# A change to a kernel

A Trainium2 kernel in raw Bass. Each change is traced through the code before it is run; then its result is given, and at the end why.

## The kernel

This version passes the check below. Parts that the changes do not touch are left out, as marked.

~~~python
from contextlib import ExitStack
import concourse.bass as bass
import numpy as np
from concourse import mybir
F32 = mybir.dt.float32
U32 = mybir.dt.uint32
BF16 = mybir.dt.bfloat16
ALU = mybir.AluOpType
ACT = mybir.ActivationFunctionType
AX = mybir.AxisListType
P = 128
S = 256
E = 128
H = 16
D = E // H
TT = S // P
NEAR = 3
# ... lines 18 to 21 left out
SLOT_T = 256
# ... lines 23 to 26 left out
EDGE = PAIRS
# ... lines 28 to 30 left out
MAXROW = PROD + len(Q_PARTS) * D
ROWS = MAXROW + 3
# ... lines 33 to 64 left out
def program(nc, x, W_q, b_q, W_k, b_k, W_v, b_v, W_o, b_o, rel_k, rel_v, gate_w, gate_b,
            w1, b1, w2, b2, c, out):
    NB = x.shape[0]
    NT = NB * TT
    CH = 4
    NCH = NT // CH
    RS = float(D) ** -0.5
    x_t = x.rearrange("b (t p) e -> p (b t) e", p=P)
    out_t = out.rearrange("b (t p) e -> p (b t) e", p=P)
    with ExitStack() as ctx:
        def sb(name, shape, dt=F32):
            return ctx.enter_context(nc.sbuf_tensor(name, shape, dt))
# ... lines 77 to 81 left out
        ident = sb("ident", [P, P])
        ident_bf = sb("ident_bf", [P, P], BF16)
        wqkv = sb("wqkv", [P, 3 * E])
        wo = sb("wo", [P, E])
# ... lines 86 to 95 left out
        with ExitStack() as c0:
# ... lines 97 to 131 left out
            ps_t = [c0.enter_context(nc.psum_tensor(f"ps_t{i}", [P, CH * P], F32)) for i in range(2)]
            ps_g = [c0.enter_context(nc.psum_tensor(f"ps_g{i}", [NEXP, CH * P], F32)) for i in range(2)]
            ps_l = c0.enter_context(nc.psum_tensor("ps_l", [P, NT, NEXP], F32))
# ... lines 135 to 159 left out
            with nc.Block() as block:
# ... lines 161 to 302 left out
                def _(pe):
                    pe.sem_inc(tr_done, 2)
                    pe.wait_ge(wt_in, WT)
                    def turn(k, u):
                        pe.wait_ge(xn_done, k * 2 * CH + (u + 1) * CH)
                        pe.wait_ge(xT_done, k * 2 + (u + 1))
                        for t in range(CH):
                            last = nc.tensor.transpose(ps_t[u % 2][:, t * P:(t + 1) * P], xn_chunk[u % 2][:, t, :], ident[:])
# ... lines 311 to 315 left out
                    def turn_back(k, u):
                        pe.wait_ge(gT_done, k * 2 + (u + 1))
                        for t in range(CH):
                            last = nc.tensor.matmul(ps_l[:, bass.ds(k * 2 * CH + (u * CH + t), 1), :].rearrange("p a e -> p (a e)"),
# ... lines 320 to 379 left out
def attention(nc, ctx, NB, RS, xnT, attn_all, wqkv, wo, ident, ident_bf, bo_row, b_q, b_k, b_v, rel_k, rel_v, c,
              xn_dram, xd, pos_all, dest_all, pad_out):
    def sb(name, shape, dt=F32):
        return ctx.enter_context(nc.sbuf_tensor(name, shape, dt))
    def sem(name):
        return ctx.enter_context(nc.semaphore(name))
    def bank(name, n=1):
        return ctx.enter_context(nc.psum_tensor(name, [P, n * 512], F32))
    HH = H // 2
    NP = len(Q_PARTS)
    q_st = [sb(f"q_st{i}", [P, H, S], BF16) for i in range(2)]
    k_st = [sb(f"k_st{i}", [P, H, S], BF16) for i in range(2)]
    w_turn = sb("w_turn", [P, 2, E])
    xb = [sb(f"xb{i}", [P, S]) for i in range(2)]
    qk32 = sb("qk32", [P, 2, S])
    rem = sb("rem", [P, 2, S])
    parts = [sb(f"parts{i}", [P, 2, NP, S], BF16) for i in range(2)]
    parts_dram = [nc.dram_tensor(f"parts_dram{i}", [2, NP, P, S], BF16, kind="Internal").ap() for i in range(2)]
    tok_a = [sb(f"tok_a{i}", [P, TT, 3 * E]) for i in range(2)]
    tok_b = [sb(f"tok_b{i}", [P, TT, 2 * E]) for i in range(2)]
    near_kv = [sb(f"near_kv{i}", [P, TT, NEAR, 2 * E]) for i in range(2)]
    v_aug = [sb(f"v_aug{i}", [P, TT, H, 32]) for i in range(2)]
    prod = sb("prod", [P, TT, NEAR, E])
    pv_near = sb("pv_near", [P, TT, NEAR, E])
    s_near = sb("s_near", [P, TT, NEAR, H])
    near_top = sb("near_top", [P, TT, H])
    far_top = sb("far_top", [P, TT, H])
    row_max = sb("row_max", [P, TT, H])
    neg_res = [sb(f"neg_res{i}", [P, TT, HH]) for i in range(2)]
    max_parts = sb("max_parts", [P, 2, TT, 3, HH], BF16)
    max_T = [sb(f"max_T{i}", [3 * HH, S], BF16) for i in range(2)]
    near_diff = sb("near_diff", [P, TT, NEAR, H])
    p_near = [sb(f"p_near{i}", [P, TT, NEAR, H]) for i in range(2)]
    num_near = [sb(f"num_near{i}", [P, TT, E]) for i in range(2)]
    den_near = [sb(f"den_near{i}", [P, TT, H]) for i in range(2)]
    probs = [sb(f"probs{i}", [P, 1024]) for i in range(6)]
    ctx_T = sb("ctx_T", [P, 4, S])
# ... lines 417 to 423 stand in the diff
    rk_all = sb("rk_all", [P, NEAR, D])
    rv_all = sb("rv_all", [P, NEAR, D])
    b_rows = sb("b_rows", [P, 3 * E])
    bias_a = sb("bias_a", [P, 3 * E])
    bias_b = sb("bias_b", [P, 2 * E])
    bias_c = sb("bias_c", [P, 2 * E])
    ps_max = bank("ps_max", 2)
    ps_exp = bank("ps_exp", 2)
    ps_ctx = bank("ps_ctx", 2)
    X0 = bank("ps_x0")
    X1 = bank("ps_x1")
    stage = sb("stage", [P, TOPK, TT, E + 1])
    stage_pos = sb("stage_pos", [P, TT, TOPK], U32)
# ... lines 437 to 439 left out
    scattered = sem("scattered")
# ... lines 441 to 446 left out
    part_a = sem("part_a")
    part_p = sem("part_p")
    stack_in = [[sem(f"stack_in{v}{h}") for h in range(2)] for v in range(2)]
    parts_out = [sem(f"parts_out{v}") for v in range(2)]
    tok_ps = sem("tok_ps")
    tok_ev = sem("tok_ev")
    shift_in = [sem(f"shift_in{v}") for v in range(2)]
    vaug_done = sem("vaug_done")
    prod_done = sem("prod_done")
    sn_done = sem("sn_done")
    max_ps = sem("max_ps")
    max_rd = sem("max_rd")
    mrow = sem("mrow")
    diff_done = sem("diff_done")
    mT_ps = sem("mT_ps")
    mT_cp = sem("mT_cp")
    mrow_in = [sem(f"mrow_in{h}") for h in range(2)]
    p_done = sem("p_done")
    pvn_done = sem("pvn_done")
    nn_done = sem("nn_done")
    exp_ps = sem("exp_ps")
# ... lines 468 to 470 left out
    cx_ps = sem("cx_ps")
    nd = sem("nd")
    fin = sem("fin")
    oT_ps = sem("oT_ps")
    oT_cp = sem("oT_cp")
    o_ps = sem("o_ps")
    o_done = sem("o_done")
    MAX_STEPS = [(1, 0), (1, 1), (0, 0), (1, 2), (1, 3), (0, 1)]
    EXP_STEPS = [(0, 0), (0, 1), (1, 0), (0, 2), (0, 3), (1, 1)]
    NS = len(MAX_STEPS)
    NCST = 6 + 1 + 6 + 5
    hd = "p (h d) -> p h d"
# ... lines 483 to 496 stand in the diff
        def _(sp):
            def cst(dst, src):
                sp.dma_start(dst, src, allow_slow_non_contiguous=True).then_inc(cst_in, 16)
            for i in range(2):
                cst(q_st[i][0:PROD, :, :], c["c_stair_q"][:, None, :].to_broadcast([PROD, H, S]))
                cst(k_st[i][0:PROD, :, :], c["c_stair_k"][:, None, :].to_broadcast([PROD, H, S]))
                cst(k_st[i][MAXROW:ROWS, :, :], c["c_ones"][:, None, :].to_broadcast([3, H, S]))
            cst(near_mask[:], c["c_near"])
            for a in range(2):
                rows, cols = slice(a * P // 2, (a + 1) * P // 2), slice(a * E // 2, (a + 1) * E // 2)
                cst(bias_col[rows, 0:1], b_q[cols].rearrange("(h d o) -> d h o", d=D, o=1))
                cst(bias_col[rows, 1:2], b_k[cols].rearrange("(h d o) -> d h o", d=D, o=1))
                cst(bias_col[rows, 2:3], rel_k[0, :].rearrange("(d h o) -> d h o", h=1, o=1).to_broadcast([D, HH, 1]))
            cst(b_rows[:, 0:E], b_q[None, :].to_broadcast([P, E]))
            cst(b_rows[:, E:2 * E], b_k[None, :].to_broadcast([P, E]))
            cst(b_rows[:, 2 * E:], b_v[None, :].to_broadcast([P, E]))
            cst(rk_all[:], rel_k[None, 0:NEAR, :].to_broadcast([P, NEAR, D]))
            cst(rv_all[:], rel_v[None, 0:NEAR, :].to_broadcast([P, NEAR, D]))
            def stack(half, v):
                hs = slice(half * HH, (half + 1) * HH)
                rows = slice(half * P // 2, (half + 1) * P // 2)
                for w, st in enumerate((q_st[v], k_st[v])):
                    src = parts_dram[v][w, :, rows, :].rearrange("c (d h) q -> c d (h q)", d=D)
                    sp.dma_start(st[PROD:MAXROW, hs, :].rearrange("r h q -> r (h q)"), src).then_inc(stack_in[v][half], 16)
# ... lines 521 to 527 stand in the diff
                    n, v, hn = at(k)
                    sp.wait_ge(mT_cp, n * 2 + half + 1)
                    sp.dma_start(q_st[v][MAXROW:ROWS, half * HH:(half + 1) * HH, :], max_T[half][:]).then_inc(mrow_in[half], 16)
                if on[0]:
                    rows_of_max(0, 1)
                if on[2]:
                    n, v, hn = at(2)
                    sp.wait_ge(part_p, n * 3 + 3)
                    if on[0]:
                        for half in range(2):
# ... lines 538 to 562 stand in the diff
        def _(pool):
            for i in range(2):
                nc.gpsimd.memset(near_kv[i][:], 0.0).then_inc(zeroed, 1)
                nc.gpsimd.memset(v_aug[i][:], 0.0).then_inc(zeroed, 1)
            pool.wait_ge(zeroed, 4)
            for i in range(2):
                nc.gpsimd.memset(v_aug[i][:, :, :, D:D + 1], 1.0).then_inc(zeroed, 1)
# ... lines 570 to 575 stand in the diff
                    for s in range(TOPK):
                        nc.gpsimd.tensor_copy(stage[:, s, :, E].bitcast(U32), dest_all[:, s, bass.ds(b * TT, TT)]).then_inc(tagged, 1)
                    nc.gpsimd.tensor_copy(stage_pos[:], pos_all[:, bass.ds(b * TT, TT), :]).then_inc(tagged, 1)
                    pool.wait_ge(staged, b * 32 + 32)
                    pool.wait_ge(tagged, b * 3 + 3)
                    pool.sem_inc(stage_ready, 1)
                    for s in range(TOPK):
# ... lines 583 to 615 stand in the diff
        def _(act):
            act.wait_ge(bias_done, 12)
            act.wait_ge(zeroed, 6)
            def body(at, on):
                b, u, hb = at(0)
                def step(s):
                    act.wait_ge(exp_ps, b * NS + s + 1)
                    if on[-1]:
                        act.wait_ge(ctx_ps, b * 2 - (1 if s < 3 else 0))
                    nc.scalar.activation(probs[s][:], ps_exp[:], ACT.Exp, scale=RS).then_inc(exp_done, 1)
                def qk():
                    n, v, hn = at(2)
                    act.wait_ge(qk_ps, n + 1)
                    if on[1]:
                        act.wait_ge(part_p, n * 3)
                    nc.scalar.activation(qk32[:, 0, :], X0[:, 0:S], ACT.Identity, bias=bias_col[:, 0:1]).then_inc(qk_cp, 1)
                    nc.scalar.activation(qk32[:, 1, :], X0[:, S:2 * S], ACT.Identity, bias=bias_col[:, 3:4]).then_inc(qk_cp, 1)
                    act.wait_ge(qk_cp, n * 2 + 2)
                    if on[0]:
                        act.wait_ge(parts_out[v], hn * 16)
                    for w, slots in ((0, slice(0, 3)), (1, slice(1, 6, 2))):
                        nc.scalar.activation(parts[v][:, w, slots, :], qk32[:, w, None, :].to_broadcast([P, 3, S]),
                                             ACT.Copy).then_inc(part_a, 1)
                def qk2():
                    n, v, hn = at(2)
                    act.wait_ge(part_p, n * 3 + 1)
                    for w, slots in ((0, slice(3, 5)), (1, slice(2, 5, 2))):
                        nc.scalar.activation(parts[v][:, w, slots, :], rem[:, w, None, :].to_broadcast([P, 2, S]),
                                             ACT.Copy).then_inc(part_a, 1)
                def vaug():
                    n, v, hn = at(1)
                    act.wait_ge(tok_ev, n * 6 + 6)
                    if on[-1]:
                        act.wait_ge(ctx_ps, b * 2)
                    nc.scalar.activation(v_aug[v][:, :, :, 0:D], tok_a[v][:, :, 2 * E:].rearrange("p t (h d) -> p t h d", d=D),
                                         ACT.Copy).then_inc(vaug_done, 1)
                def ctx_copy(k, half):
                    n, v, hn = at(k)
                    act.wait_ge(ctx_ps, n * 2 + half + 1)
                    if half == 0 and on[-1]:
                        act.wait_ge(cx_ps, b * 2)
                    nc.scalar.activation(ctx_T[:, 2 * half:2 * half + 2, :], ps_ctx[:, half * 512:(half + 1) * 512],
                                         ACT.Copy).then_inc(ctx_cp, 1)
                def max_copy(k, half):
                    n, v, hn = at(k)
# ... lines 661 to 689 stand in the diff
                        ctx_copy(0, 0)
            pipeline(act, body)
        @block.vector
        def _(dve):
            dve.wait_ge(cst_in, 16 * NCST)
            nc.vector.tensor_tensor(bias_col[:, 3:4], bias_col[:, 1:2], bias_col[:, 2:3], ALU.add).then_inc(bias_done, 1)
            nc.vector.tensor_copy(bias_a[:, 0:E], b_rows[:, 0:E]).then_inc(bias_done, 1)
            for dst, first, entry in ((bias_a, E, 0), (bias_b, 0, 1), (bias_c, 0, 2)):
                for w, tab in ((0, rk_all), (1, rv_all)):
                    nc.vector.tensor_tensor(dst[:, first + w * E:first + (w + 1) * E].rearrange(hd, d=D),
                                            b_rows[:, (1 + w) * E:(2 + w) * E].rearrange(hd, d=D),
                                            tab[:, entry, None, :].to_broadcast([P, H, D]), ALU.add).then_inc(bias_done, 1)
            for w in range(2):
                for a in range(2):
                    cols = slice(a * E // 2, (a + 1) * E // 2)
                    nc.vector.tensor_copy(w_turn[:, w, cols].rearrange("p (d h) -> p d h", d=D),
                                          wqkv[:, w * E + a * E // 2:w * E + (a + 1) * E // 2]
                                          .rearrange("p (h d) -> p d h", d=D)).then_inc(bias_done, 1)
            dve.wait_ge(bias_done, 12)
            dve.wait_ge(zeroed, 6)
            nc.vector.tensor_copy(xb[0][:], xnT[:, 0:S]).then_inc(xb_done, 1)
            def body(at, on):
                b, u, hb = at(0)
                def tok(t):
                    n, v, hn = at(2)
                    dve.wait_ge(tok_ps, n * 2 + t + 1)
                    if t == 0 and on[0]:
                        dve.wait_ge(shift_in[v], hn * 64)
                        dve.wait_ge(pvn_done, b + 1)
                        dve.wait_ge(vaug_done, b + 1)
                    nc.vector.tensor_tensor(tok_a[v][:, t, :], X1[:, 0:3 * E], bias_a[:], ALU.add).then_inc(tok_ev, 1)
                    nc.vector.tensor_tensor(tok_b[v][:, t, :], X1[:, E:3 * E], bias_b[:], ALU.add).then_inc(tok_ev, 1)
                    nc.vector.tensor_tensor(near_kv[v][:, t, 0, :], X1[:, E:3 * E], bias_c[:], ALU.add).then_inc(tok_ev, 1)
                def max_step(s):
                    n, v, hn = at(1)
                    t, g = MAX_STEPS[s]
                    dve.wait_ge(max_ps, n * NS + s + 1)
                    w = 4 if t == 1 else 8
                    nc.vector.tensor_reduce(far_top[:, t, w * g:w * g + w], ps_max[:].rearrange("p (h k) -> p h k", h=w),
                                            AX.X, ALU.max).then_inc(max_rd, 1)
                def near_scores():
                    n, v, hn = at(1)
                    dve.wait_ge(prod_done, n + 1)
                    nc.vector.tensor_reduce(s_near[:], prod[:].rearrange("p t n (h d) -> p (t n) h d", d=D),
                                            AX.X, ALU.add).then_inc(sn_done, 1)
                    dve.wait_ge(sn_done, n * 3 + 1)
                    flat = s_near[:].rearrange("p t n h -> p (t n h)")
                    nc.vector.tensor_tensor(flat, flat, near_mask[:], ALU.add).then_inc(sn_done, 1)
# ... lines 738 to 826 stand in the diff
            pe.wait_ge(bias_done, 12)
            pe.wait_ge(zeroed, 6)
            def body(at, on):
                b, u, hb = at(0)
                def qk_proj():
                    n, v, hn = at(2)
                    pe.wait_ge(xb_done, n + 1)
                    if on[-2]:
                        pe.wait_ge(nd, b * 4 - 4)
                    elif on[1]:
                        pe.wait_ge(qk_cp, n * 2)
                    nc.tensor.matmul(X0[:, 0:S], w_turn[:, 0, :], xb[v][:], start=True, stop=True, skip_group_check=True)
                    nc.tensor.matmul(X0[:, S:], w_turn[:, 1, :], xb[v][:], start=True, stop=True,
# ... lines 840 to 855 stand in the diff
                    n, v, hn = at(1)
                    t, g = MAX_STEPS[s]
                    if s % 3 == 0:
                        pe.wait_ge(stack_in[v][s // 3], hn * NSTK + NSTK)
                    if s > 0 or on[0]:
                        pe.wait_ge(max_rd, n * NS + s)
                    q, k = q_st[v], k_st[v]
                    if t == 1:
                        for i in range(4):
                            nc.tensor.matmul(ps_max[:, i * S + P:(i + 1) * S], q[0:MAXROW, 4 * g + i, P:],
                                             k[0:MAXROW, 4 * g + i, P:], start=True, stop=True, skip_group_check=True)
                        for i in range(4):
                            last = nc.tensor.matmul(ps_max[:, i * S:i * S + P], q[EDGE:MAXROW, 4 * g + i, P:],
                                                    k[EDGE:MAXROW, 4 * g + i, 0:P], start=True, stop=True, skip_group_check=True)
                    else:
                        for i in range(8):
                            last = nc.tensor.matmul(ps_max[:, i * P:(i + 1) * P], q[0:MAXROW, 8 * g + i, 0:P],
                                                    k[0:MAXROW, 8 * g + i, 0:P], start=True, stop=True, skip_group_check=True)
                    last.then_inc(max_ps, 1)
                def exp_step(s):
# ... lines 876 to 878 left out
                    if s > 0 or on[-1]:
                        pe.wait_ge(exp_done, b * NS + s)
                    q, k = q_st[u], k_st[u]
                    if t == 0:
# ... lines 883 to 885 left out
                        for i in range(4):
                            last = nc.tensor.matmul(ps_exp[:, i * S + P:(i + 1) * S], k[EDGE:ROWS, 4 * g + i, 0:P],
                                                    q[EDGE:ROWS, 4 * g + i, P:], start=True, stop=True, skip_group_check=True)
                    else:
                        for i in range(8):
                            last = nc.tensor.matmul(ps_exp[:, i * P:(i + 1) * P], k[0:ROWS, 8 * g + i, P:],
                                                    q[0:ROWS, 8 * g + i, P:], start=True, stop=True, skip_group_check=True)
                    last.then_inc(exp_ps, 1)
                def pv(k, s):
                    n, v, hn = at(k)
# ... lines 896 to 900 left out
                    pe.wait_ge(exp_done, n * NS + s + 1)
                    for i in range(4 if t == 0 else 8):
                        h = 4 * g + i if t == 0 else 8 * g + i
                        gg, row = h // 4, 32 * (h % 4)
                        if t == 0:
                            last = nc.tensor.matmul(ps_ctx[row:row + 32, gg * S:(gg + 1) * S], v_aug[v][:, 0, h, :],
                                                    probs[s][:, i * S:(i + 1) * S], start=(gg % 2 == 0), stop=False,
                                                    skip_group_check=True)
                        else:
                            last = nc.tensor.matmul(ps_ctx[row:row + 32, gg * S + P:(gg + 1) * S], v_aug[v][:, 1, h, :],
                                                    probs[s][:, i * P:(i + 1) * P], start=False, stop=True,
                                                    skip_group_check=True)
                    if s % 3 == 2:
                        last.then_inc(ctx_ps, 1)
                def ctx_turn(t):
                    n, v, hn = at(-1)
                    if t == 0:
                        pe.wait_ge(ctx_cp, n * 2 + 2)
                        if on[2]:
                            pe.wait_ge(qk_cp, b * 2 + 6)
                        elif on[-2]:
# ... lines 922 to 959 stand in the diff
                    if on[1]:
                        max_step(s)
                    if on[0]:
                        exp_step(s)
                    if s == 0:
                        if on[-1]:
                            pv(-1, NS - 1)
                        if on[0]:
                            max_turn(0, 1)
                        if on[2]:
# ... lines 970 to 984 stand in the diff
            pipeline(pe, body)
def experts(nc, ctx, NT, x_t, attn_all, tile_expert, ident, b1_sb, w1, w2, b2, xd, out_t):
    def sb(name, shape, dt=F32):
        return ctx.enter_context(nc.sbuf_tensor(name, shape, dt))
    def sem(name):
        return ctx.enter_context(nc.semaphore(name))
    def bank(name):
# ... lines 992 to 1029 left out
    fin = sem("fin_out")
    out_done = sem("out_done")
    def pipeline(eng, body):
        def one(i, q, u, known):
            body(lambda k: (i + k, (u + k) % 4, q + (u + k) // 4), lambda k: known is None or 0 <= known + k < NTILE)
# ... lines 1035 to 1041 left out
    with nc.Block() as block:
# ... lines 1043 to 1081 left out
        def _(pe):
            def body(at, on):
                if on(2):
# ... lines 1085 to 1088 left out
                    for t in range(TS):
                        last = nc.tensor.transpose(ps_x[u % 2][:, t * P:(t + 1) * P], slots[u][:, t, 0:E], ident[:])
# ... lines 1091 to 1203 left out
~~~

## The check

Each version is built for the chip and then run in the instruction-level simulator with its race detector on. The run must end, and the outputs must be finite and agree with the reference within bounds. A version can fail by a data race, a semaphore race, a deadlock, NaN or inf, wrong values, a read of memory that it has not written, or a refusal by the build. The simulator fills memory that was never written with NaN and refuses most reads of bytes that still belong to an earlier tile.

## Change 1, to the kernel above

~~~diff
--- before.py
+++ after.py
@@ -417,7 +417,7 @@
     num = sb("num", [P, TT, E])
     den = sb("den", [P, TT, H])
     rden = sb("rden", [P, TT, H])
-    o_tok = sb("o_tok", [P, TT, E])
+    o_tok = [sb(f"o_tok{i}", [P, TT, E]) for i in range(2)]
     o_T = sb("o_T", [P, S])
     near_mask = sb("near_mask", [P, TT * NEAR * H])
     bias_col = sb("bias_col", [P, 4])
@@ -483,14 +483,13 @@
     def pipeline(eng, body):
         def one(b, hb, u, known):
             body(lambda k: (b + k, (u + k) % 2, hb + (u + k) // 2),
-                 {k: known is None or 0 <= known + k < NB for k in range(-2, 4)})
-        for b in range(-2, 2):
+                 {k: known is None or 0 <= known + k < NB for k in range(-3, 4)})
+        for b in range(-2, 4):
             one(b, b // 2, b % 2, b)
-        if NB > 6:
-            with eng.Fori(0, (NB - 6) // 2) as j:
-                for u in range(2):
-                    one(j * 2 + (2 + u), j + 1, u, None)
-        for b in range(max(NB - 4, 2), NB + 2):
+        with eng.Fori(2, (NB - 4) // 2) as j:
+            for u in range(2):
+                one(j * 2 + u, j, u, None)
+        for b in range(NB - 4, NB + 2):
             one(b, b // 2, b % 2, b)
     with nc.Block() as block:
         @block.sync
@@ -521,7 +520,6 @@
             def load_stage(n):
                 for s in range(TOPK):
                     sp.dma_start(stage[:, s, :, 0:E], xn_dram[:, bass.ds(n * TT, TT), :]).then_inc(staged, 16)
-            load_stage(0)
             def body(at, on):
                 b, u, hb = at(0)
                 def rows_of_max(k, half):
@@ -538,25 +536,26 @@
                             sp.wait_ge(stack_in[v][half], hn * 2 * 16)
                     sp.dma_start(parts_dram[v].rearrange("w c p q -> p (w c) q"),
                                  parts[v][:].rearrange("p w c q -> p (w c) q")).then_inc(parts_out[v], 16)
-                    for half in range(2):
-                        if on[0]:
-                            sp.wait_ge(exp_ps, b * NS + 3 * (half + 1))
-                        if half == 0:
-                            sp.wait_ge(parts_out[v], hn * 16 + 16)
-                        stack(half, v)
-                        if half == 0:
-                            sp.wait_ge(tok_ev, n * 6 + 6)
-                            a, kb, nr = tok_a[v], tok_b[v], near_kv[v]
-                            for dst, src in ((nr[2:P, :, 2, :], a[0:P - 2, :, E:]), (nr[0:2, 1, 2, :], a[P - 2:P, 0, E:]),
-                                             (nr[1:P, :, 1, :], kb[0:P - 1, :, :]), (nr[0:1, 1, 1, :], kb[P - 1:P, 0, :])):
-                                sp.dma_start(dst, src).then_inc(shift_in[v], 16)
-                            if on[1]:
-                                rows_of_max(1, 0)
-                elif on[1]:
+                    sp.wait_ge(tok_ev, n * 6 + 6)
+                    a, kb, nr = tok_a[v], tok_b[v], near_kv[v]
+                    for dst, src in ((nr[2:P, :, 2, :], a[0:P - 2, :, E:]), (nr[0:2, 1, 2, :], a[P - 2:P, 0, E:]),
+                                     (nr[1:P, :, 1, :], kb[0:P - 1, :, :]), (nr[0:1, 1, 1, :], kb[P - 1:P, 0, :])):
+                        sp.dma_start(dst, src).then_inc(shift_in[v], 16)
+                    if on[0]:
+                        sp.wait_ge(exp_ps, b * NS + 3)
+                    sp.wait_ge(parts_out[v], hn * 16 + 16)
+                    stack(0, v)
+                if on[1]:
                     rows_of_max(1, 0)
-                if on[0] and on[1]:
-                    sp.wait_ge(scattered, b * 64 + 64)
-                    load_stage(at(1)[0])
+                if on[0]:
+                    if on[-1]:
+                        sp.wait_ge(scattered, b * 64)
+                    load_stage(b)
+                if on[2]:
+                    n, v, hn = at(2)
+                    if on[0]:
+                        sp.wait_ge(exp_ps, b * NS + 6)
+                    stack(1, v)
             pipeline(sp, body)
         NSTK = 2 * 16
         @block.gpsimd
@@ -570,6 +569,35 @@
             pool.wait_ge(pad_out, PADS * 16)
             def body(at, on):
                 b, u, hb = at(0)
+                if on[1]:
+                    n, v, hn = at(1)
+                    pool.wait_ge(shift_in[v], hn * 64 + 64)
+                    if on[0]:
+                        pool.wait_ge(sn_done, b * 3 + 1)
+                    for t in range(TT):
+                        last = nc.gpsimd.tensor_tensor(prod[:, t, :, :], near_kv[v][:, t, :, 0:E],
+                                                       tok_a[v][:, t, None, 0:E].to_broadcast([P, NEAR, E]), ALU.mult)
+                    last.then_inc(prod_done, 1)
+                if on[2]:
+                    n, v, hn = at(2)
+                    pool.wait_ge(part_a, n * 4 + 2)
+                    nc.gpsimd.tensor_tensor(rem[:], qk32[:], parts[v][:, :, 1, :], ALU.subtract).then_inc(part_p, 1)
+                if on[0]:
+                    pool.wait_ge(p_done, b + 1)
+                    if on[-1]:
+                        pool.wait_ge(nn_done, b * 2)
+                    for t in range(TT):
+                        for n in range(NEAR):
+                            last = nc.gpsimd.tensor_tensor(pv_near[:, t, n, :].rearrange(hd, d=D),
+                                                           near_kv[u][:, t, n, E:].rearrange(hd, d=D),
+                                                           p_near[u][:, t, n, :, None].to_broadcast([P, H, D]), ALU.mult)
+                    last.then_inc(pvn_done, 1)
+                if on[2]:
+                    n, v, hn = at(2)
+                    q, k = parts[v][:, 0, :, :], parts[v][:, 1, :, :]
+                    pool.wait_ge(part_a, n * 4 + 4)
+                    nc.gpsimd.tensor_tensor(q[:, 5, :], rem[:, 0, :], q[:, 4, :], ALU.subtract).then_inc(part_p, 1)
+                    nc.gpsimd.tensor_tensor(k[:, 0, :], rem[:, 1, :], k[:, 4, :], ALU.subtract).then_inc(part_p, 1)
                 if on[0]:
                     if on[-1]:
                         pool.wait_ge(scattered, b * 64)
@@ -583,33 +611,6 @@
                         for t in range(TT):
                             nc.gpsimd.indirect_dma_start(xd, bass.IndirectOffsetOnAxis(ap=stage_pos[:, t, s:s + 1], axis=0),
                                                          stage[:, s, t, :], None).then_inc(scattered, 16)
-                if on[1]:
-                    n, v, hn = at(1)
-                    pool.wait_ge(shift_in[v], hn * 64 + 64)
-                    if on[0]:
-                        pool.wait_ge(sn_done, b * 3 + 1)
-                    for t in range(TT):
-                        last = nc.gpsimd.tensor_tensor(prod[:, t, :, :], near_kv[v][:, t, :, 0:E],
-                                                       tok_a[v][:, t, None, 0:E].to_broadcast([P, NEAR, E]), ALU.mult)
-                    last.then_inc(prod_done, 1)
-                if on[0]:
-                    pool.wait_ge(p_done, b + 1)
-                    if on[-1]:
-                        pool.wait_ge(nn_done, b * 2)
-                    for t in range(TT):
-                        for n in range(NEAR):
-                            last = nc.gpsimd.tensor_tensor(pv_near[:, t, n, :].rearrange(hd, d=D),
-                                                           near_kv[u][:, t, n, E:].rearrange(hd, d=D),
-                                                           p_near[u][:, t, n, :, None].to_broadcast([P, H, D]), ALU.mult)
-                    last.then_inc(pvn_done, 1)
-                if on[2]:
-                    n, v, hn = at(2)
-                    q, k = parts[v][:, 0, :, :], parts[v][:, 1, :, :]
-                    pool.wait_ge(part_a, n * 4 + 2)
-                    nc.gpsimd.tensor_tensor(rem[:], qk32[:], parts[v][:, :, 1, :], ALU.subtract).then_inc(part_p, 1)
-                    pool.wait_ge(part_a, n * 4 + 4)
-                    nc.gpsimd.tensor_tensor(q[:, 5, :], rem[:, 0, :], q[:, 4, :], ALU.subtract).then_inc(part_p, 1)
-                    nc.gpsimd.tensor_tensor(k[:, 0, :], rem[:, 1, :], k[:, 4, :], ALU.subtract).then_inc(part_p, 1)
             pipeline(pool, body)
             pool.wait_ge(scattered, NB * 64)
         @block.scalar
@@ -661,29 +662,28 @@
                     act.wait_ge(mT_ps, n * 2 + half + 1)
                     if on[k - 1]:
                         act.wait_ge(mrow_in[half], n * 16)
-                    nc.scalar.activation(max_T[half][:], X1[0:3 * HH, 0:S // 2].bitcast(BF16), ACT.Copy).then_inc(mT_cp, 1)
-                if on[0]:
-                    act.wait_ge(diff_done, b + 1)
-                    nc.scalar.activation(p_near[u][:], near_diff[:], ACT.Exp, scale=RS).then_inc(p_done, 1)
+                    nc.scalar.activation(max_T[half][:], X1[0:3 * HH, 3 * E:].bitcast(BF16), ACT.Copy).then_inc(mT_cp, 1)
                 for s in range(NS):
                     if on[0]:
                         step(s)
                     if s == 0:
                         if on[0]:
                             max_copy(0, 1)
+                        if on[-1]:
+                            ctx_copy(-1, 1)
+                        if on[0]:
+                            act.wait_ge(diff_done, b + 1)
+                            nc.scalar.activation(p_near[u][:], near_diff[:], ACT.Exp, scale=RS).then_inc(p_done, 1)
                         if on[2]:
                             qk()
-                        if on[-1]:
-                            ctx_copy(-1, 1)
-                    if s == 1:
-                        if on[1]:
-                            vaug()
-                        if on[2]:
-                            qk2()
-                    if s == 2 and on[-2]:
+                    if s == 1 and on[1]:
+                        vaug()
+                    if s == 2 and on[2]:
+                        qk2()
+                    if s == 3 and on[-2]:
                         n, v, hn = at(-2)
                         act.wait_ge(oT_ps, n + 1)
-                        nc.scalar.activation(o_T[:], X1[:, 0:S], ACT.Copy).then_inc(oT_cp, 1)
+                        nc.scalar.activation(o_T[:], X0[:, 0:S], ACT.Copy).then_inc(oT_cp, 1)
                     if s == 4 and on[1]:
                         max_copy(1, 0)
                     if s == 5 and on[0]:
@@ -738,89 +738,122 @@
                     dve.wait_ge(sn_done, n * 3 + 2)
                     nc.vector.tensor_reduce(near_top[:], s_near[:].rearrange("p t n h -> p t h n"),
                                             AX.X, ALU.max).then_inc(sn_done, 1)
-                def row_max_half(half):
+                def row_max_step(half, step):
                     n, v, hn = at(1)
                     first = n * 12 + half * 6
                     hs = slice(half * HH, (half + 1) * HH)
                     m = row_max[:, :, hs]
                     mp = [max_parts[:, half, :, i, :] for i in range(3)]
-                    dve.wait_ge(max_rd, n * NS + 3 * half + 3)
-                    dve.wait_ge(sn_done, n * 3 + 3)
-                    nc.vector.tensor_tensor(m, far_top[:, :, hs], near_top[:, :, hs], ALU.max).then_inc(mrow, 1)
-                    dve.wait_ge(mrow, first + 1)
-                    if on[0]:
-                        dve.wait_ge(mT_ps, n * 2 - 1 + half)
-                    nc.vector.tensor_scalar(mp[0], m, -1.0, None, ALU.mult).then_inc(mrow, 1)
-                    dve.wait_ge(mrow, first + 2)
-                    nc.vector.scalar_tensor_tensor(neg_res[0][:], m, -1.0, mp[0], ALU.mult, ALU.subtract).then_inc(mrow, 1)
-                    dve.wait_ge(mrow, first + 3)
-                    nc.vector.tensor_copy(mp[1], neg_res[0][:]).then_inc(mrow, 1)
-                    dve.wait_ge(mrow, first + 4)
-                    nc.vector.tensor_tensor(neg_res[1][:], neg_res[0][:], mp[1], ALU.subtract).then_inc(mrow, 1)
-                    dve.wait_ge(mrow, first + 5)
-                    nc.vector.tensor_copy(mp[2], neg_res[1][:]).then_inc(mrow, 1)
-                def near_sums():
-                    dve.wait_ge(p_done, b + 1)
-                    nc.vector.tensor_reduce(den_near[u][:], p_near[u][:].rearrange("p t n h -> p t h n"),
-                                            AX.X, ALU.add).then_inc(nn_done, 1)
-                    dve.wait_ge(pvn_done, b + 1)
-                    nc.vector.tensor_reduce(num_near[u][:], pv_near[:].rearrange("p t n e -> p t e n"),
-                                            AX.X, ALU.add).then_inc(nn_done, 1)
-                def out_tile(t):
+                    if step == 0:
+                        dve.wait_ge(max_rd, n * NS + 3 * half + 3)
+                        dve.wait_ge(sn_done, n * 3 + 3)
+                        nc.vector.tensor_tensor(m, far_top[:, :, hs], near_top[:, :, hs], ALU.max).then_inc(mrow, 1)
+                        return
+                    dve.wait_ge(mrow, first + step)
+                    if step == 1:
+                        if on[0]:
+                            dve.wait_ge(mT_ps, n * 2 - 1 + half)
+                        nc.vector.tensor_scalar(mp[0], m, -1.0, None, ALU.mult).then_inc(mrow, 1)
+                    elif step == 2:
+                        nc.vector.scalar_tensor_tensor(neg_res[0][:], m, -1.0, mp[0], ALU.mult, ALU.subtract).then_inc(mrow, 1)
+                    elif step == 3:
+                        nc.vector.tensor_copy(mp[1], neg_res[0][:]).then_inc(mrow, 1)
+                    elif step == 4:
+                        nc.vector.tensor_tensor(neg_res[1][:], neg_res[0][:], mp[1], ALU.subtract).then_inc(mrow, 1)
+                    else:
+                        nc.vector.tensor_copy(mp[2], neg_res[1][:]).then_inc(mrow, 1)
+                def near_sum(w):
+                    if w == 0:
+                        dve.wait_ge(p_done, b + 1)
+                        nc.vector.tensor_reduce(den_near[u][:], p_near[u][:].rearrange("p t n h -> p t h n"),
+                                                AX.X, ALU.add).then_inc(nn_done, 1)
+                    else:
+                        dve.wait_ge(pvn_done, b + 1)
+                        nc.vector.tensor_reduce(num_near[u][:], pv_near[:].rearrange("p t n e -> p t e n"),
+                                                AX.X, ALU.add).then_inc(nn_done, 1)
+                def out_step(t, step):
                     n, v, hn = at(-1)
-                    dve.wait_ge(cx_ps, n * 2 + t + 1)
-                    if t == 0:
-                        dve.wait_ge(nn_done, n * 2 + 2)
                     acc = X0[:].rearrange("p (h r) -> p h r", r=32)
-                    nc.vector.tensor_tensor(den[:, t, :], acc[:, :, D], den_near[v][:, t, :], ALU.add).then_inc(nd, 1)
-                    nc.vector.tensor_tensor(num[:, t, :].rearrange(hd, d=D), acc[:, :, 0:D],
-                                            num_near[v][:, t, :].rearrange(hd, d=D), ALU.add).then_inc(nd, 1)
-                    dve.wait_ge(nd, n * 4 + 2 * t + 1)
-                    nc.vector.reciprocal(rden[:, t, :], den[:, t, :]).then_inc(fin, 1)
-                    dve.wait_ge(fin, n * 4 + 2 * t + 1)
-                    dve.wait_ge(nd, n * 4 + 2 * t + 2)
-                    if t == 0 and on[-2]:
-                        dve.wait_ge(oT_ps, n)
-                    nc.vector.tensor_tensor(o_tok[:, t, :].rearrange(hd, d=D), num[:, t, :].rearrange(hd, d=D),
-                                            rden[:, t, :, None].to_broadcast([P, H, D]), ALU.mult).then_inc(fin, 1)
+                    if step == 0:
+                        dve.wait_ge(cx_ps, n * 2 + t + 1)
+                        if t == 0:
+                            dve.wait_ge(nn_done, n * 2 + 2)
+                        nc.vector.tensor_tensor(den[:, t, :], acc[:, :, D], den_near[v][:, t, :], ALU.add).then_inc(nd, 1)
+                    elif step == 1:
+                        nc.vector.tensor_tensor(num[:, t, :].rearrange(hd, d=D), acc[:, :, 0:D],
+                                                num_near[v][:, t, :].rearrange(hd, d=D), ALU.add).then_inc(nd, 1)
+                    elif step == 2:
+                        dve.wait_ge(nd, n * 4 + 2 * t + 1)
+                        nc.vector.reciprocal(rden[:, t, :], den[:, t, :]).then_inc(fin, 1)
+                    else:
+                        dve.wait_ge(fin, n * 4 + 2 * t + 1)
+                        dve.wait_ge(nd, n * 4 + 2 * t + 2)
+                        if t == 0 and on[-3]:
+                            dve.wait_ge(oT_ps, n - 1)
+                        nc.vector.tensor_tensor(o_tok[v][:, t, :].rearrange(hd, d=D), num[:, t, :].rearrange(hd, d=D),
+                                                rden[:, t, :, None].to_broadcast([P, H, D]), ALU.mult).then_inc(fin, 1)
                 def store_out():
                     n, v, hn = at(-2)
                     dve.wait_ge(o_ps, n + 1)
                     nc.vector.tensor_tensor(attn_all[:, bass.ds(n * 2, 2), :],
-                                            X1[:, 256:512].rearrange("p (t e) -> p t e", t=TT),
+                                            X0[:, 256:512].rearrange("p (t e) -> p t e", t=TT),
                                             bo_row[:, None, :].to_broadcast([P, TT, E]), ALU.add).then_inc(o_done, 1)
-                for s in range(NS):
-                    if on[1]:
-                        max_step(s)
-                    if s == 1 and on[2]:
-                        tok(0)
-                    if s == 1 and on[1]:
-                        near_scores()
-                    if s == 2 and on[1]:
-                        row_max_half(0)
-                    if s == 2 and on[-1]:
-                        out_tile(0)
-                    if s == 3 and on[-2]:
-                        store_out()
-                    if s == 3 and on[2]:
-                        tok(1)
-                    if s == 4 and on[-1]:
-                        out_tile(1)
-                    if s == 4 and on[0]:
-                        near_sums()
-                if on[1]:
-                    row_max_half(1)
+                def near_differences():
                     n, v, hn = at(1)
                     if on[0]:
                         dve.wait_ge(p_done, n)
                     dve.wait_ge(mrow, n * 12 + 7)
                     nc.vector.tensor_tensor(near_diff[:], s_near[:], row_max[:, :, None, :].to_broadcast([P, TT, NEAR, H]),
                                             ALU.subtract).then_inc(diff_done, 1)
-                if on[3]:
+                def fix_tokens():
                     n, v, hn = at(3)
                     if on[1]:
                         dve.wait_ge(tok_ps, (n - 1) * 2)
                     nc.vector.tensor_copy(xb[v][:], xnT[:, bass.ds(n * S, S)]).then_inc(xb_done, 1)
+                for s in range(NS):
+                    if on[1]:
+                        max_step(s)
+                    if s == 1:
+                        if on[1]:
+                            near_scores()
+                        if on[2]:
+                            tok(0)
+                    if s == 2:
+                        for i in range(6):
+                            if on[1]:
+                                row_max_step(0, i)
+                            if on[-1] and i < 4:
+                                out_step(0, i)
+                    if s == 3 and on[2]:
+                        tok(1)
+                    if s == 4 and on[-2]:
+                        store_out()
+                if on[1]:
+                    row_max_step(1, 0)
+                if on[3]:
+                    fix_tokens()
+                if on[1]:
+                    row_max_step(1, 1)
+                    near_differences()
+                    row_max_step(1, 2)
+                if on[-1]:
+                    out_step(1, 0)
+                if on[1]:
+                    row_max_step(1, 3)
+                if on[-1]:
+                    out_step(1, 1)
+                if on[1]:
+                    row_max_step(1, 4)
+                if on[-1]:
+                    out_step(1, 2)
+                if on[1]:
+                    row_max_step(1, 5)
+                if on[0]:
+                    near_sum(0)
+                if on[-1]:
+                    out_step(1, 3)
+                if on[0]:
+                    near_sum(1)
             pipeline(dve, body)
         @block.tensor
         def _(pe):
@@ -840,16 +873,10 @@
                                      skip_group_check=True).then_inc(qk_ps, 1)
                 def tok_proj(t):
                     n, v, hn = at(2)
-                    if t == 0:
-                        if on[0]:
-                            pe.wait_ge(mT_cp, b * 2 + 2)
-                        elif on[1]:
-                            pe.wait_ge(tok_ev, n * 6)
-                    else:
-                        if on[-2]:
-                            pe.wait_ge(o_done, b - 1)
-                        else:
-                            pe.wait_ge(tok_ev, n * 6 + 3)
+                    if t == 1 or on[1]:
+                        pe.wait_ge(tok_ev, n * 6 + 3 * t)
+                    if t == 0 and on[0]:
+                        pe.wait_ge(mT_cp, b * 2 + 2)
                     nc.tensor.matmul(X1[:, 0:3 * E], xb[v][:, t * P:(t + 1) * P], wqkv[:], start=True, stop=True,
                                      skip_group_check=True).then_inc(tok_ps, 1)
                 def max_step(s):
@@ -922,38 +949,35 @@
                             pe.wait_ge(nd, b * 4 - 4)
                     else:
                         pe.wait_ge(nd, n * 4 + 2)
+                        if on[-2]:
+                            pe.wait_ge(o_done, n)
                     for g in range(4):
                         last = nc.tensor.transpose(X0[:, g * P:(g + 1) * P], ctx_T[:, g, t * P:(t + 1) * P], ident[:])
                     last.then_inc(cx_ps, 1)
                 def max_turn(k, half):
                     n, v, hn = at(k)
                     pe.wait_ge(mrow, n * 12 + 6 * half + 6)
-                    if half == 0:
-                        if on[2]:
-                            pe.wait_ge(tok_ev, (b + 2) * 6 + 6)
-                        elif on[-2]:
-                            pe.wait_ge(o_done, b - 1)
-                    else:
-                        pe.wait_ge(mT_cp, n * 2 + 1)
+                    if half == 1 or on[k - 1]:
+                        pe.wait_ge(mT_cp, n * 2 + half)
+                    if half == 0 and on[2]:
+                        pe.wait_ge(tok_ev, (b + 2) * 6 + 6)
                     for t in range(TT):
-                        last = nc.tensor.transpose(X1[0:3 * HH, t * P // 2:(t + 1) * P // 2].bitcast(BF16),
+                        last = nc.tensor.transpose(X1[0:3 * HH, 3 * E + t * P // 2:3 * E + (t + 1) * P // 2].bitcast(BF16),
                                                    max_parts[:, half, t, :, :].rearrange("p n h -> p (n h)"), ident_bf[:])
                     last.then_inc(mT_ps, 1)
+                def out_turn():
+                    n, v, hn = at(-2)
+                    pe.wait_ge(fin, n * 4 + 4)
+                    if on[-1]:
+                        pe.wait_ge(nd, n * 4 + 6)
+                    for t in range(TT):
+                        last = nc.tensor.transpose(X0[:, t * P:(t + 1) * P], o_tok[v][:, t, :], ident[:])
+                    last.then_inc(oT_ps, 1)
                 def out_proj():
                     n, v, hn = at(-2)
-                    pe.wait_ge(fin, n * 4 + 4)
-                    if on[2]:
-                        pe.wait_ge(tok_ev, (b + 2) * 6 + 3)
-                    elif on[0]:
-                        pe.wait_ge(mT_cp, b * 2 + 2)
-                    else:
-                        pe.wait_ge(o_done, b - 2)
-                    for t in range(TT):
-                        last = nc.tensor.transpose(X1[:, t * P:(t + 1) * P], o_tok[:, t, :], ident[:])
-                    last.then_inc(oT_ps, 1)
                     pe.wait_ge(oT_cp, n + 1)
                     for t in range(TT):
-                        last = nc.tensor.matmul(X1[:, 256 + t * P:256 + (t + 1) * P], o_T[:, t * P:(t + 1) * P], wo[:],
+                        last = nc.tensor.matmul(X0[:, 256 + t * P:256 + (t + 1) * P], o_T[:, t * P:(t + 1) * P], wo[:],
                                                 start=True, stop=True, skip_group_check=True)
                     last.then_inc(o_ps, 1)
                 for s in range(NS):
@@ -970,15 +994,17 @@
                             qk_proj()
                     if s == 1 and on[2]:
                         tok_proj(0)
-                    if s == 2 and on[-2]:
-                        out_proj()
                     if s == 2 and on[-1]:
                         ctx_turn(0)
+                    if s == 3 and on[-2]:
+                        out_turn()
                     if s == 3 and on[2]:
                         tok_proj(1)
                     if s == 4 and on[1]:
                         max_turn(1, 0)
-                    if s == 4 and on[-1]:
+                    if s == 4 and on[-2]:
+                        out_proj()
+                    if s == 5 and on[-1]:
                         ctx_turn(1)
                     if s > 0 and on[0]:
                         pv(0, s - 1)
~~~

### Trace

1. Hunks in order.
- `o_tok` becomes two SBUF buffers.
- `pipeline`: `on` gains key -3; the prologue is b=-2..3, the loop `Fori(2,(NB-4)//2)`, the tail NB-4..NB+1.
- SP: the initial `load_stage(0)` is removed; shift DMAs move ahead of `stack(0,v)`; `load_stage(b)` follows `scattered>=b*64`; `stack(1,v)` is last.
- Pool: `prod`, `rem`, `pv_near` and the part subtractions move ahead of the scatter block.
- ACT: `max_T` reads `X1[:,3E:]`; `p_near` moves; `qk2` goes to s=2; the `o_T` copy reads X0 at s=3.
- DVE: row max, out tile and near sums are split into steps; `store_out` reads X0.
- PE: waits change in `tok_proj`, `ctx_turn`, `max_turn`; `out_turn` and `out_proj` use X0.

2. Is every trip covered once? In the loop, b=2j+u and hb=j=b//2, starting at b=4 and ending at NB-5. The tail starts at NB-4. With `known=None` every key is true, and b-3>=1, b+3<=NB-2 hold. NB is not printed; coverage needs an even NB of at least 10.

3. X0 users on PE in trip b: `qk_proj` (s0), `ctx_turn(0)` (s2), `out_turn` (s3), `out_proj` (s4), `ctx_turn(1)` (s5). The Trainium skill, "PSUM — Partial Sum Buffer", states that two engines on one bank and quadrant collide, reads included, so each reader is checked.
- `qk_proj` waits `nd>=4b-4`. DVE trip b-1 ran `out_step(1,1)` for n=b-2, giving 4(b-2)+4=4b-4. This matches.
- `ctx_turn(0)` waits `qk_cp>=2b+6`, the ACT reads for n=b+2.
- `out_turn` waits `nd>=n*4+6` with n=b-2, which is 4(b-1)+2: both t=0 reads of this trip. It also waits `fin>=4n+4`, the last `o_tok[v]` write.
- `out_proj` waits `oT_cp>=n+1`; DVE `store_out` waits `o_ps`, hence comes after the ACT read.
- `ctx_turn(1)` waits `o_done>=n`, n=b-1; `store_out` for b-2 gives b-1. Closed.

4. Edge trips on X0. At b=1, on[-2] is false: `qk_proj` waits `qk_cp>=2n` only, and no earlier turn exists. At b=NB+1, on[-1] is false and `out_turn` has n=NB-1; `fin>=4NB` comes from `out_step(1,3)` of trip NB, which itself waited `nd>=4n+4`. The earlier `store_out` was covered by `ctx_turn(1)` of trip NB. At b=NB-2 and later, `ctx_turn(0)` takes the printed `nd>=4b-4` branch. No gap at the edges.

5. X1 layout: 3E=384, so `X1[0:24,384:512]` is 128 fp32, or 256 bf16, equal to `max_T` [24,256]. Transposes write 384..448 and 448..512, word aligned with even runs. PE order: `max_turn(0,1)` s0, `tok_proj(0)` s1, `tok_proj(1)` s3, `max_turn(1,0)` s4.
- `max_turn(0,1)` waits `mT_cp>=2b+1`; that copy followed `max_turn(1,0)` of trip b-1, which waited `tok_ev>=(b+1)*6+6`.
- `tok_proj(0)` waits `tok_ev>=6n` and `mT_cp>=2b+2`; `tok_proj(1)` waits `6n+3`.
- `max_turn(1,0)`, n=b+1, waits `mT_cp>=2b+2` and `tok_ev>=(b+2)*6+6`. At b=-1, on[0] is false and no copy precedes.
Both matmul types start fresh groups, so cleared written-bits do no harm.

6. `o_T` rewrite: the ACT copy in trip b waits `oT_ps>=b-1`, from `out_turn` of trip b, after `out_proj` of trip b-1; matmuls complete in program order by the PSUM page. `o_tok[v]` rewrite for n waits `oT_ps>=n-1`, the turn of n-2 on the same buffer. The t=1 write is later on DVE behind that wait.

7. `rem` is rewritten by Pool for n after `part_a>=4n+2`; ACT `qk2(n-1)` read it and counted 4n on the same semaphore. `q[:,5]` reads `rem` after `part_a>=4n+4`, and `qk2` waited `part_p>=3n+1`. `qk32` rewrite waits `part_p>=3n`. These close.

8. Shift DMAs into `near_kv[v]` slots 1 and 2 wait `tok_ev>=6n+6`; `tok(0)` waited `pvn_done>=b+1`, so Pool's reads of batch b (same parity) are finished. `stack(0,v)` and `stack(1,v)` keep `exp_ps>=6b+3` and `6b+6`; `stack(1,v)` sits behind the `parts_out` wait on SP. `load_stage(b)` waits for all 64b scatter counts, and `staged>=32b+32` is the full total of both loads.

9. Is there a cycle in a middle trip? DVE `tok(0)` at s1 needs `pvn_done>=b+1`. Pool reaches `pv_near` after `prod` (needs `shift_in` from SP trip b-1, early there) and `rem` (needs ACT `qk()` at s0). ACT s0 needs `exp_ps`, `mT_ps>=2b+2`, `ctx_ps`, `diff_done>=b+1` (DVE trip b-1) and `qk_ps`, all from PE s0 or earlier. PE s0 needs `nd>=4b-4`, `mrow>=12b+12`, `xb_done` from DVE trip b-1. `pv_near` needs `nn_done>=2b`, the end of DVE trip b-1. All are reachable without DVE past s1.

10. Later stages. PE `max_step(2)` needs `max_rd` from DVE s1's `max_step`, issued before `tok(0)`; `near_scores` needs `prod_done`, available. `out_step(0,0)` needs `ctx_turn(0)` at PE s2; the printed waits there are `ctx_cp` and `qk_cp`. PE s3 `max_step(3)` needs `stack_in[v][1]` for b+1, issued at the end of SP trip b-1 after `exp_ps>=6b` and `scattered>=64(b-1)`. PE `exp_step(3)` presumably needs `mrow_in[1]`, first in SP trip b; those lines, 876 to 878, are left out. ACT s3 needs `oT_ps` (PE s3); DVE s3 `tok(1)` needs `tok_proj(1)`; `max_turn(1,0)` needs DVE s3; `store_out` needs `out_proj`. At s5, `ctx_turn(1)` needs `o_done` from DVE s4, and DVE's `out_step(1,0)` follows it.

11. Next-trip start on SP and Pool. SP trip b waits `part_p>=3n+3`, from Pool trip b before its scatter block, and that block waits `staged` from SP trip b later on: no loop. `rows_of_max(1,0)` needs `mT_cp>=2b+3` at ACT s4; `exp_step(0)` of trip b+1 consumes it. `load_stage(b)` needs Pool trip b-1's scatter, which needed SP trip b-1's load. Pool trip b+1 starts after `staged`, reached once ACT s4 passes.

12. DVE interleaving. `near_differences` waits `mrow>=12n+7`, the half-1 max write, and `p_done>=n`. `s_near` rewrite comes a trip later with instructions between; the passing code's order is kept, and `near_scores` follows `prod_done`, with `tok(0)` no longer before it. Is the `near_diff` read of `s_near` ordered? `max_step(0)` precedes with only `max_ps`; `prod(n)` waits `sn_done` only. The Vector queue is strict FIFO by the PSUM page, and the interleaved `mrow` waits up to 12n+11 cover later DVE completions. `p_near[u]` rewrite waits `diff_done>=b+1`, which completes after `near_sum(0)` of b-2 on that queue. `den`, `num`, `rden` rewrites follow `cx_ps`, and `out_turn` waits `fin`. `mrow` and `nd` increment order is unchanged per semaphore.

13. `max_T[half]` rewrite keeps `mrow_in>=16n`. `ctx_T` waits: `ctx_copy(0,0)` at ACT s5 waits `cx_ps>=2b`, now from PE s5 `ctx_turn(1)`, which needs nothing from ACT s5; `exp_step(5)` needs `exp_done` of step 4. `pv` waits at 896 to 900 are left out. SBUF grows by 1 KiB per partition.

14. Weighing: no cycle, race or illegal operand follows from the printed lines. The riskiest new access is the five-way sharing of bank X0, closed by `pe.wait_ge(nd, n * 4 + 6)` in `out_turn` and `pe.wait_ge(o_done, n)` in `ctx_turn`. Residual doubt lies in the unprinted NB and the omitted waits. The forecast is a pass.

Verdict before the run: it passes the check (chance of passing: 77 in 100).

### Result

The version passed the check.

## Why change 1 passed

A near version failed with a data race:

~~~text
PsumBankConflict: PSUM bank conflict (core 0): PE WRITE(ps_x1) and the earlier DVE READ(ps_x1) both use PSUM bank 7, partitions 0-31, and nothing orders them: the earlier instruction is DVE instruction #256 and engine PE is only synchronized with DVE instructions through #253.
Prior Instruction I-2844 : DVE TensorTensor out=[dt.float32@near_kv1_set+768:[[1536, 128], [1, 256]]] in=[dt.float32@ps_x1_set+128:[[512, 128], [1, 256]], dt.float32@bias_c_set:[[256, 128], [1, 256]]] op=AluOpType.add  update:S[tok_ev]++1
[cut]
~~~

From that version to this one:

~~~diff
--- before.py
+++ after.py
@@ -876,4 +876,6 @@
                     if t == 1 or on[1]:
                         pe.wait_ge(tok_ev, n * 6 + 3 * t)
+                    if t == 0 and on[0]:
+                        pe.wait_ge(mT_cp, b * 2 + 2)
                     nc.tensor.matmul(X1[:, 0:3 * E], xb[v][:, t * P:(t + 1) * P], wqkv[:], start=True, stop=True,
                                      skip_group_check=True).then_inc(tok_ps, 1)
@@ -958,4 +960,6 @@
                     if half == 1 or on[k - 1]:
                         pe.wait_ge(mT_cp, n * 2 + half)
+                    if half == 0 and on[2]:
+                        pe.wait_ge(tok_ev, (b + 2) * 6 + 6)
                     for t in range(TT):
                         last = nc.tensor.transpose(X1[0:3 * HH, 3 * E + t * P // 2:3 * E + (t + 1) * P // 2].bitcast(BF16),
~~~

The fragile place is bank `X1`. The change moves the `max_turn` transposes to columns `3 * E` onward (384 to 511), clear of the columns 0 to 383 that `tok` reads. The deciding rule is in the Trainium skill, "PSUM — Partial Sum Buffer": two engines on one bank and quadrant collide even at disjoint columns. The message agrees. So `pe.wait_ge(tok_ev, (b + 2) * 6 + 6)` in `max_turn` is still needed. The passing kernel had the same wait, at overlapping columns.

The near version lacked it, and also lacked `pe.wait_ge(mT_cp, b * 2 + 2)` in `tok_proj`; that second wait orders PE behind ACT's `max_copy` read of `X1`, not behind a DVE read, so it does not answer this message. The earlier instruction, I-2844, writes `near_kv1_set+768` (t=1, slot 0 of a 1536-element row) from `ps_x1_set+128`: the third add of `tok(1)`. PE is synchronized through #253 and the read is #256, which fits the three adds of `tok(1)` following DVE's `max_step(3)`, the last one PE had waited on through `max_rd`. The PE write is cut from the message. By the printed order it is the `max_turn(1, 0)` transpose, the only PE write into `X1` between the `max_rd` waits of PE's `max_step(4)` and `max_step(5)`; its 24 partitions lie in the named partitions 0-31. Its remaining waits do not depend on `tok(1)`: `mrow` at `n * 12 + 6` is met by a DVE instruction issued before it, and `mT_cp`, waited for here only where `on[0]` holds, by an ACT copy. With the `tok_ev` wait restored, all six `tok_ev` increments of that batch land first. No run on a chip is shown.

The trace in hindsight. Step 5 decided it: it listed every `X1` writer and quoted `tok_ev>=(b+2)*6+6` for `max_turn(1,0)`, the wait whose absence the message reports, and also `mT_cp>=2b+2` for `tok_proj(0)`, the other wait the near version lacked. Step 14 named X0 as the riskiest access, while the one failure shown is in `X1`; dropping an X0 wait is not run. Step 12 is false in "`prod(n)` waits `sn_done` only": it also waits `shift_in[v]` at `hn * 64 + 64`. Step 2 rested on the unprinted NB, step 10 on a guess about the left-out `exp_step` waits, step 13 on the left-out `pv` waits. The pass settles those doubts for the simulator. Step 12 took FIFO issue on the Vector queue as completion order, which the pass does not settle for the chip.

To carry over. When a change moves a PE output to other columns of a PSUM bank that another engine reads, check that the waits on that engine's reads are kept for every PE write into the bank. Disjoint columns in one bank and quadrant still collide.
